# Projection phase: layer norm, transposes and modulation of the next chunk overlapped with the current chunk's Q/K/V work

A Trainium2 kernel in raw Bass, reviewed for correctness before it was run.

## The reference

~~~python
import numpy as np
import jax
import jax.numpy as jnp
def _softmax(x, axis=-1):
    return jax.nn.softmax(x, axis=axis)
def _gelu(x):
    return jax.nn.gelu(x, approximate=True)
def _silu(x):
    return jax.nn.silu(x)
def _sigmoid(x):
    return jax.nn.sigmoid(x)
def _layernorm(x, axis=-1, eps=1e-05):
    m = jnp.mean(x, axis=axis, keepdims=True)
    v = jnp.var(x, axis=axis, keepdims=True)
    return (x - m) / jnp.sqrt(v + eps)
def _scatter_add(tgt, idx, src, axis=0):
    return tgt.at[idx].add(src)
def _segment_sum(src, seg, n):
    return jax.ops.segment_sum(src, seg, n)
kernel_name = 'mk_adaln_d1_jaxref_r4_f0587b'
def setup_inputs(seed: int=0):
    np.random.seed(seed)
    _w = jnp.asarray
    def _L0_attn_setup():
        import jax, jax.numpy as jnp
        import numpy as np
        B, S, E, H, P = (2, 512, 256, 16, 512)
        HD = E // H
        key = jax.random.key(seed)
        ks = jax.random.split(key, 10)
        std = E ** (-0.5)
        x = jax.random.normal(ks[0], (B, S, E), jnp.float32)
        Wq = jax.random.normal(ks[1], (E, E), jnp.float32) * std
        Wk = jax.random.normal(ks[2], (E, E), jnp.float32) * std
        Wv = jax.random.normal(ks[3], (E, E), jnp.float32) * std
        Wo = jax.random.normal(ks[4], (E, E), jnp.float32) * std
        rel_key = jax.random.normal(ks[5], (P, HD), jnp.float32) * 0.02
        z = jnp.zeros((E,), jnp.float32)
        return {'x': x, 'Wq': Wq, 'bq': z, 'Wk': Wk, 'bk': z, 'Wv': Wv, 'bv': z, 'Wo': Wo, 'bo': z, 'rel_key': rel_key}
    _L0_attn_in = _L0_attn_setup()
    def _L0_ffn_setup():
        import jax, jax.numpy as jnp
        import numpy as np
        B, S, D, O, E, K = (2, 512, 256, 256, 8, 2)
        key = jax.random.key(seed)
        ks = jax.random.split(key, 6)
        def w(k, shape, fan_in):
            return jax.random.normal(k, shape, jnp.float32) * fan_in ** (-0.5)
        return {'x': jax.random.normal(ks[0], (B, S, D), jnp.float32), 'gate_w': w(ks[1], (E, D), D), 'gate_b': jnp.zeros((E,), jnp.float32), 'w1': w(ks[2], (E, D, O), D), 'b1': jnp.zeros((E, O), jnp.float32), 'w2': w(ks[3], (E, O, O), O), 'b2': jnp.zeros((E, O), jnp.float32), 'w3': w(ks[4], (E, O, O), O), 'b3': jnp.zeros((E, O), jnp.float32)}
    _L0_ffn_in = _L0_ffn_setup()
    _L0_c = _w((lambda *s: np.random.randn(*s).astype(np.float32) * 0.05)(4, 256))
    _L0_wmod = _w((lambda *s: np.random.randn(*s).astype(np.float32) * 0.05)(256, 6 * 256) * 256 ** (-0.5))
    _d = {'L0_attn_x': _L0_attn_in['x'], 'L0_attn_Wq': _L0_attn_in['Wq'], 'L0_attn_bq': _L0_attn_in['bq'], 'L0_attn_Wk': _L0_attn_in['Wk'], 'L0_attn_bk': _L0_attn_in['bk'], 'L0_attn_Wv': _L0_attn_in['Wv'], 'L0_attn_bv': _L0_attn_in['bv'], 'L0_attn_Wo': _L0_attn_in['Wo'], 'L0_attn_bo': _L0_attn_in['bo'], 'L0_attn_rel_key': _L0_attn_in['rel_key'], 'L0_ffn_gate_w': _L0_ffn_in['gate_w'], 'L0_ffn_gate_b': _L0_ffn_in['gate_b'], 'L0_ffn_w1': _L0_ffn_in['w1'], 'L0_ffn_b1': _L0_ffn_in['b1'], 'L0_ffn_w2': _L0_ffn_in['w2'], 'L0_ffn_b2': _L0_ffn_in['b2'], 'L0_ffn_w3': _L0_ffn_in['w3'], 'L0_ffn_b3': _L0_ffn_in['b3'], 'L0_c': _L0_c, 'L0_wmod': _L0_wmod}
    _x0 = _d['L0_attn_x']
    _d['L0_attn_x'] = jax.random.normal(jax.random.fold_in(jax.random.key(seed), 1), (4, 2048, 256), dtype=_x0.dtype)
    del _x0
    return _d
def reference(L0_attn_x, L0_attn_Wq, L0_attn_bq, L0_attn_Wk, L0_attn_bk, L0_attn_Wv, L0_attn_bv, L0_attn_Wo, L0_attn_bo, L0_attn_rel_key, L0_ffn_gate_w, L0_ffn_gate_b, L0_ffn_w1, L0_ffn_b1, L0_ffn_w2, L0_ffn_b2, L0_ffn_w3, L0_ffn_b3, L0_c, L0_wmod):
    def _L0_attn_ref(x, Wq, bq, Wk, bk, Wv, bv, Wo, bo, rel_key):
        import jax, jax.numpy as jnp
        import numpy as np
        B, S, E, H, P = (2, 512, 256, 16, 512)
        HD = E // H
        b, s, e = x.shape
        p, hd = rel_key.shape
        h = e // hd
        scale = hd ** (-0.5)
        def split_heads(t):
            return t.reshape(b, s, h, hd).transpose(0, 2, 1, 3)
        q = split_heads(x @ Wq + bq)
        k = split_heads(x @ Wk + bk)
        v = split_heads(x @ Wv + bv)
        scores = jnp.einsum('bhid,bhjd->bhij', q, k)
        rel = jnp.einsum('bhid,pd->bhip', q, rel_key)
        i = jnp.arange(s)[:, None]
        j = jnp.arange(s)[None, :]
        rel_idx = jnp.clip(j - i + p - 1, 0, p - 1)
        bias = jnp.take_along_axis(rel, jnp.broadcast_to(rel_idx[None, None], (b, h, s, s)), axis=3)
        causal = j <= i
        logits = jnp.where(causal[None, None], (scores + bias) * scale, -jnp.inf)
        attn = jax.nn.softmax(logits, axis=-1)
        out = jnp.einsum('bhij,bhjd->bhid', attn, v)
        out = out.transpose(0, 2, 1, 3).reshape(b, s, e)
        return out @ Wo + bo
    def _L0_ffn_ref(x, gate_w, gate_b, w1, b1, w2, b2, w3, b3):
        import jax, jax.numpy as jnp
        import numpy as np
        B, S, D, O, E, K = (2, 512, 256, 256, 8, 2)
        probs = jax.nn.softmax(x @ gate_w.T + gate_b, axis=-1)
        _, topi = jax.lax.top_k(probs, K)
        onehot = jax.nn.one_hot(topi, E, dtype=probs.dtype)
        cw = jnp.einsum('bske,bsk->bse', onehot, probs[..., :K])
        out = jnp.zeros(x.shape[:2] + (O,), x.dtype)
        for e in range(E):
            h = jax.nn.relu(x @ w1[e] + b1[e])
            h = jax.nn.relu(h @ w2[e] + b2[e])
            h = h @ w3[e] + b3[e]
            out = out + cw[..., e:e + 1] * h
        return out
    x = L0_attn_x
    mod = (_silu(L0_c) @ L0_wmod).reshape(L0_c.shape[0], 6, 1, -1)
    sa, ca, ga, sb, cb, gb = (mod[:, 0], mod[:, 1], mod[:, 2], mod[:, 3], mod[:, 4], mod[:, 5])
    ga = (2 * (ga >= 0) - 1) * jnp.maximum(jnp.abs(ga), 0.25)
    gb = (2 * (gb >= 0) - 1) * jnp.maximum(jnp.abs(gb), 0.25)
    h = _layernorm(x, axis=-1) * (1 + ca) + sa
    x = x + ga * _L0_attn_ref(h, L0_attn_Wq, L0_attn_bq, L0_attn_Wk, L0_attn_bk, L0_attn_Wv, L0_attn_bv, L0_attn_Wo, L0_attn_bo, L0_attn_rel_key)
    h = _layernorm(x, axis=-1) * (1 + cb) + sb
    x = x + gb * _L0_ffn_ref(h, L0_ffn_gate_w, L0_ffn_gate_b, L0_ffn_w1, L0_ffn_b1, L0_ffn_w2, L0_ffn_b2, L0_ffn_w3, L0_ffn_b3)
    return x
_drawn_inputs = setup_inputs
def setup_inputs(seed=0):
    import zlib
    import numpy as np
    out = dict(_drawn_inputs(seed))
    spreads = {'L0_attn_bq': (0.0, 2.0),
     'L0_attn_bk': (0.0, 2.0),
     'L0_attn_bv': (0.0, 0.305),
     'L0_attn_bo': (0.0, 0.323),
     'L0_ffn_gate_b': (0.0, 0.611),
     'L0_ffn_b1': (0.0, 2.0),
     'L0_ffn_b2': (0.0, 2.0),
     'L0_ffn_b3': (0.0, 0.8)}
    factors = {'L0_attn_rel_key': 53.731, 'L0_ffn_w1': 2.689}
    for name, (base, spread) in spreads.items():
        noise = np.random.default_rng([zlib.crc32(name.encode()), seed]).standard_normal(out[name].shape)
        drawn = base * np.exp(spread * noise) if base else spread * noise
        out[name] = jnp.asarray(drawn.astype(out[name].dtype))
    for name, factor in factors.items():
        out[name] = (out[name] * factor).astype(out[name].dtype)
    return out
~~~

## The kernel before

This version passed the check below.

Parts that the change does not touch are left out, as marked.

~~~python
from contextlib import ExitStack
import concourse.bass as bass
from concourse import mybir
ALU = mybir.AluOpType
ACT = mybir.ActivationFunctionType
AX = mybir.AxisListType
F32 = mybir.dt.float32
F16 = mybir.dt.float16
U32 = mybir.dt.uint32
B, S, E = 4, 2048, 256
H, D, W = 16, 16, 512
P = 128
NB = S // P
EH = E // P
HH = 8
CH = 512
CPB = S // CH
NX, TOP = 8, 2
G = 8
EPS = 1e-5
SCALE = D ** -0.5
KR = 4 * D + 1
NJ = W // P + 1
TAB = 760
TAB0 = 632
FARI = NJ
MASK = 30000.0
class PhaseMemory:
# ... lines 29 to 36 left out
    def sb(self, name, shape, dt=F32):
        return self.ctx.enter_context(self.nc.sbuf_tensor(f"{self.tag}_{name}", shape, dt))
    def ps(self, name, shape):
        return self.ctx.enter_context(self.nc.psum_tensor(f"{self.tag}_{name}", shape, F32))
    def sem(self, name):
        self.taken.append(self.nc.alloc_semaphore(name=f"{self.tag}_{name}"))
# ... lines 43 to 45 left out
def phase_modulation(nc, io, keep):
    with PhaseMemory(nc, "mod") as a:
# ... lines 48 to 69 left out
        with nc.Block() as block:
# ... lines 71 to 122 left out
            def _(act):
                act.wait_ge(loaded, 32)
                act.activation(e_c[:, :, :], cT[:, :, :], ACT.Exp, scale=-1.0).then_inc(act_exp, 1)
            @block.vector
            def _(dve):
# ... lines 128 to 136 left out
                link(dve.tensor_tensor(silu[:, :, :], cT[:, :, :], rec[:, :, :], ALU.mult))
                dve.tensor_copy(silu_b[:, :, :, :], silu[:, :, :].unsqueeze(3).broadcast_to([P, EH, B, P])).then_inc(silu_ready, 1)
                link(dve.tensor_scalar(relx[:, P:P + W], relT[:, :], relT[:, 0:1], None, ALU.subtract))
                dve.memset(relx[:, 0:P], 0.0)
                link(dve.tensor_copy(relx[:, P + W:], relx[:, P + W - 1:P + W].broadcast_to([D, TAB + 2 * G - P - W])))
                link(dve.tensor_copy(relh[:, :], relx[:, :]))
                dve.tensor_tensor(rell[:, :], relx[:, :], relh[:, :], ALU.subtract).then_inc(rel_ready, 1)
                dve.wait_ge(pool_step, 2)
                with nc.allow_low_precision("zeros and one one"):
# ... lines 146 to 164 left out
            def _(pe):
# ... lines 166 to 172 left out
                for b in range(B):
                    for k, kind in enumerate((2, 5)):
                        for eh in range(EH):
                            last = pe.matmul(pg[b][:, k, :], silu_b[:, eh, b, :],
                                             wmod[:, eh, kind * E:(kind + 1) * E],
                                             start=(eh == 0), stop=(eh == EH - 1))
                    last.then_inc(gate_ready, 1)
def inverse_root(dve, out, sd, ve, t1, t2, step, n):
    dve.reciprocal(t1, sd).then_inc(step, 1)
    dve.wait_ge(step, n + 1)
    dve.tensor_tensor(t2, t1, ve, ALU.mult).then_inc(step, 1)
    dve.wait_ge(step, n + 2)
    dve.scalar_tensor_tensor(out=t2, in0=t2, scalar=-0.5, in1=t1, op0=ALU.mult, op1=ALU.mult).then_inc(step, 1)
    dve.wait_ge(step, n + 3)
    dve.scalar_tensor_tensor(out=out, in0=t2, scalar=1.5, in1=t1, op0=ALU.add, op1=ALU.mult).then_inc(step, 1)
    dve.wait_ge(step, n + 4)
def phase_project(nc, io, keep):
    with PhaseMemory(nc, "prj") as a:
        JT = CH // P
        wq, wk, wv = (a.sb(n, [P, EH, E]) for n in ("wq", "wk", "wv"))
        bq, bk, r0, bkr = (a.sb(n, [P, EH]) for n in ("bq", "bk", "r0", "bkr"))
        bv = a.sb("bv", [P, E])
        x = a.sb("x", [P, 2, JT, E])
        stats = a.sb("stats", [P, 2, JT, 6])
        tick = a.sb("tick", [P, 1])
        mod_now = a.sb("mod_now", [P, 2, EH])
        mv = a.sb("mv", [P, 2, JT, 2])
        ve, sd, r1, r2, rstd = (a.sb(n, [P, 2, JT]) for n in ("ve", "sd", "r1", "r2", "rstd"))
        xn = a.sb("xn", [P, 2, JT, E])
        hT = a.sb("hT", [P, 2, EH, CH])
        qf = a.sb("qf", [P, 4, CH])
        hi = a.sb("hi", [P, 4, CH], F16)
        lo = a.sb("lo", [P, 4, CH], F16)
        vx = a.sb("vx", [P, JT, H, 2 * D])
        tp = [a.ps(f"tp{i}", [P, CH]) for i in range(EH)]
        qp = [a.ps(f"qp{i}", [P, CH]) for i in range(4)]
        vp = [a.ps(f"vp{i}", [P, 2, E]) for i in range(2)]
        weights, biases = a.sem("weights"), a.sem("biases")
        x_in = a.sems("x_in", 2)
        xn_done, tp_done, hT_done = (a.sems(n, 2) for n in ("xn_done", "tp_done", "hT_done"))
        ln_step, once = a.sem("ln_step"), a.sem("once")
        mod_set = a.sem("mod_set")
        var_done, sd_done = a.sems("var_done", 2), a.sems("sd_done", 2)
        LN = 6
        qp_done, qf_done, hi_done, lo_done, hi_out, lo_out = (
            a.sems(n, 4) for n in ("qp_done", "qf_done", "hi_done", "lo_done", "hi_out", "lo_out"))
        vp_done, vx_done, vx_out = (a.sems(n, 2) for n in ("vp_done", "vx_done", "vx_out"))
        xv = io["x"].rearrange("b (c j p) e -> (b c) p j e", j=JT, p=P)
        NI = B * CPB // 2
        with nc.Block() as block:
            def low(dve, it, n):
                dve.wait_ge(hi_done[n], it + 1)
                dve.wait_ge(lo_out[n], it * 16)
                dve.tensor_tensor(lo[:, n, :], qf[:, n, :], hi[:, n, :], ALU.subtract).then_inc(lo_done[n], 1)
            @block.gpsimd
            def _(pool):
                for w, name in ((wq, "wq"), (wk, "wk"), (wv, "wv")):
                    pool.dma_start(w[:, :, :], io[name].rearrange("(e p) n -> p e n", p=P)).then_inc(weights, 16)
                for w, name in ((bq, "bq"), (bk, "bk"), (r0, "r0")):
                    pool.dma_start(w[:, :], io[name]).then_inc(biases, 16)
                pool.dma_start(bv[:, :], io["bv"].partition_broadcast(P)).then_inc(biases, 16)
                with pool.Fori(0, NI) as t:
                    for s in range(2):
                        pool.wait_ge(xn_done[s], t)
                        pool.dma_start(x[:, s], xv[bass.ds(t * 2 + s, 1)].rearrange("o p j e -> p (o j) e")).then_inc(x_in[s], 16)
            @block.vector
            def _(dve):
                dve.memset(vx[:, :, :, D:], 1.0)
                dve.wait_ge(biases, 64)
                dve.tensor_tensor(bkr[:, :], bk[:, :], r0[:, :], ALU.add).then_inc(once, 1)
                dve.wait_ge(once, 1)
                with dve.Fori(0, NI) as t:
                    for s in range(2):
                        it = t * 2 + s
                        dve.wait_ge(x_in[s], t * 16 + 16)
                        for j in range(JT):
                            last = dve.bn_stats(stats[:, s, j, :], x[:, s, j, :])
                        last.then_inc(ln_step, 1)
                        dve.wait_ge(ln_step, it * LN + 1)
                        dve.memset(tick[:, :], 0.0)
                        for j in range(JT):
                            last = dve.bn_aggr(mv[:, s, j, :], stats[:, s, j, :])
                        last.then_inc(ln_step, 1)
                        dve.wait_ge(ln_step, it * LN + 2)
                        dve.tensor_scalar(ve[:, s, :], mv[:, s, :, 1], EPS, None, ALU.add).then_inc(var_done[s], 1)
                        dve.wait_ge(sd_done[s], t + 1)
                        inverse_root(dve, rstd[:, s, :], sd[:, s, :], ve[:, s, :], r1[:, s, :], r2[:, s, :], ln_step, it * LN + 2)
                        dve.wait_ge(tp_done[s], t)
                        for j in range(JT):
                            last = dve.tensor_scalar(xn[:, s, j, :], x[:, s, j, :], mv[:, s, j, 0:1], rstd[:, s, j:j + 1],
                                                     ALU.subtract, ALU.mult)
                        last.then_inc(xn_done[s], 1)
                        for n in range(4):
                            dve.wait_ge(qp_done[n], it + 1)
                            dve.wait_ge(lo_done[n], it)
                            bias = bq[:, n:n + 1] if n < 2 else bkr[:, n - 2:n - 1]
                            dve.tensor_scalar(qf[:, n, :], qp[n][:, :], bias, None, ALU.add).then_inc(qf_done[n], 1)
                            if n:
                                low(dve, it, n - 1)
                        low(dve, it, 3)
                        for n in range(2):
                            dve.wait_ge(vp_done[n], it + 1)
                            dve.wait_ge(vx_out[n], it * 16)
                            for j in range(2):
                                last = dve.tensor_tensor(vx[:, 2 * n + j, :, 0:D],
                                                         vp[n][:, j, :].rearrange("p (h d) -> p h d", d=D),
                                                         bv[:, :].rearrange("p (h d) -> p h d", d=D), ALU.add)
                            last.then_inc(vx_done[n], 1)
            @block.scalar
            def _(act):
                with act.Fori(0, B) as b:
                    for k, name in enumerate(("shift_a", "scale_a")):
                        act.activation(mod_now[:, k, :].unsqueeze(2), keep[name][:, :, bass.ds(b, 1)], ACT.Copy).then_inc(mod_set, 1)
                    act.wait_ge(mod_set, b * 2 + 2)
                    with act.Fori(0, CPB // 2) as u:
                        t = b * (CPB // 2) + u
                        for s in range(2):
                            it = t * 2 + s
                            act.wait_ge(var_done[s], t + 1)
                            act.activation(sd[:, s, :], ve[:, s, :], ACT.Sqrt).then_inc(sd_done[s], 1)
                            act.wait_ge(tp_done[s], t + 1)
                            act.wait_ge(vp_done[1], it - s)
                            for eh in range(EH):
                                last = act.activation(hT[:, s, eh, :], tp[eh][:, :], ACT.Identity,
                                                      bias=mod_now[:, 0, eh:eh + 1],
                                                      scale=mod_now[:, 1, eh:eh + 1])
                            last.then_inc(hT_done[s], 1)
                            for n in range(4):
                                act.wait_ge(qf_done[n], it + 1)
                                act.wait_ge(hi_out[n], it * 16)
                                act.wait_ge(lo_done[n], it)
                                act.activation(hi[:, n, :], qf[:, n, :], ACT.Copy).then_inc(hi_done[n], 1)
            @block.tensor
            def _(pe):
                pe.wait_ge(weights, 48)
                with pe.Fori(0, NI) as t:
                    for s in range(2):
                        it = t * 2 + s
                        pe.wait_ge(xn_done[s], t + 1)
                        pe.wait_ge(hT_done[1 - s], t + s)
                        for eh in range(EH):
                            for j in range(JT):
                                last = pe.transpose(tp[eh][:, j * P:(j + 1) * P], xn[:, s, j, eh * P:(eh + 1) * P],
                                                    keep["ident"][:, :])
                        last.then_inc(tp_done[s], 1)
                        pe.wait_ge(hT_done[s], t + 1)
                        for n in range(4):
                            w = wq if n < 2 else wk
                            pe.wait_ge(qf_done[n], it)
                            for eh in range(EH):
                                last = pe.matmul(qp[n][:, :], w[:, eh, (n % 2) * P:(n % 2 + 1) * P], hT[:, s, eh, :],
                                                 start=(eh == 0), stop=(eh == EH - 1))
                            last.then_inc(qp_done[n], 1)
                        for n in range(2):
                            pe.wait_ge(vx_done[n], it)
                            for j in range(2):
                                for eh in range(EH):
                                    last = pe.matmul(vp[n][:, j, :], hT[:, s, eh, (2 * n + j) * P:(2 * n + j + 1) * P],
                                                     wv[:, eh, :], start=(eh == 0), stop=(eh == EH - 1))
                            last.then_inc(vp_done[n], 1)
            @block.sync
            def _(sp):
                with sp.Fori(0, NI * 2) as it:
                    for n in range(4):
                        dst = io["s_q"] if n < 2 else io["s_k"]
                        for part, (buf, done, out) in enumerate(((hi, hi_done, hi_out), (lo, lo_done, lo_out))):
                            sp.wait_ge(done[n], it + 1)
                            sp.dma_start(dst[part, bass.ds(it * JT, JT), (n % 2) * P:(n % 2 + 1) * P, :].rearrange("i r t -> r i t"),
                                         buf[:, n, :].rearrange("p (i t) -> p i t", t=P)).then_inc(out[n], 16)
                    for n in range(2):
                        sp.wait_ge(vx_done[n], it + 1)
                        sp.dma_start(io["s_v"][bass.ds(it * JT + 2 * n, 2)].rearrange("i p h d -> p i (h d)"),
                                     vx[:, 2 * n:2 * n + 2, :, :].rearrange("p i h d -> p i (h d)")).then_inc(vx_out[n], 16)
                for n in range(4):
                    sp.wait_ge(hi_out[n], NI * 32)
                    sp.wait_ge(lo_out[n], NI * 32)
                for n in range(2):
                    sp.wait_ge(vx_out[n], NI * 32)
def phase_row_max(nc, io, keep):
    NG, Q, TW, NBUF = P // G, 4, 1024, 4
    NQ = NG // Q
    IA, IP = 3, TW // P
    parts = lambda i: 1 if i < IP else 2
    by_act = lambda i, g, p: i >= IA and p == 0 and (i >= IP or g % Q > 0)
    in_quad = lambda i: Q if i >= IP else Q - 1
    TBUF = (0, NBUF - 1)
    def tiles(i):
        row, k, groups, both = [], 0, [0] * NBUF, [0] * NBUF
        for s in range(2):
            for g in range(NG):
                if (s, g) == (1, Q):
                    row.append((0, "transpose", 0, TBUF[0], 0, both[TBUF[0]]))
                    both[TBUF[0]] += 1
                for p in range(parts(i)):
                    buf = k % NBUF
                    row.append((s, g, p, buf, groups[buf], both[buf]))
                    groups[buf], both[buf], k = groups[buf] + 1, both[buf] + 1, k + 1
        row.append((1, "transpose", 0, TBUF[1], 0, both[TBUF[1]]))
        return row
    in_pass = lambda i: 2 * NG * parts(i) // NBUF
    T = B // 2
    full = lambda i, t, tile: T * sum(map(in_pass, range(i))) + t * in_pass(i) + tile[4] + 1
    free = lambda i, t, tile: full(i, t, (0, 0, 0, 0, 0)) - 1 + (t + i * T) * (tile[3] in TBUF) + tile[5]
    stashed = lambda i, t, s, q: (t + (i - IA) * T) * NQ + s * (NQ // 2) + q // 2
    quads = lambda i, t, s, q: ((t + (i - IA) * T) * 2 + s) * NQ + q
    def order(eng, prepare=None, group=None, transposed=None):
        for i in range(NB):
            with eng.Fori(0, T) as t:
                u = t + i * T
                if prepare:
                    prepare(i, t, u)
                for tile in tiles(i):
                    if tile[1] == "transpose":
                        transposed and transposed(i, t, u, tile)
                    elif group:
                        group(i, t, u, tile)
    with PhaseMemory(nc, "max") as a:
        kA = a.sb("kA", [P, 2, EH, S], F16)
        qn = a.sb("qn", [P, 2, EH, P], F16)
        qe = a.sb("qe", [P, 2, EH, HH * P], F16)
        qbd = a.sb("qbd", [P, 2, EH, NG, HH, G], F16)
        qex = a.sb("qex", [P, 2, NG, H, G], F16)
        stash = a.sb("stash", [P, 2, Q, TW], F16)
# ... lines 396 to 404 left out
        with nc.Block() as block:
            @block.sync
            def _(sp):
                def prepare(i, t, u):
                    for s in range(2):
# ... lines 410 to 415 left out
                        blk = t * (2 * NB) + (s * NB + i)
                        sp.dma_start(qn[:, s], io["s_q"][0, bass.ds(blk, 1)].rearrange("o (e r) t -> r (o e) t", e=EH)).then_inc(q_in[s], 16)
                        for e in range(EH):
                            sp.dma_start(qe[:, s, e, :], io["s_q"][0, bass.ds(blk, 1), e * P:(e + 1) * P, :]
# ... lines 420 to 437 left out
            def _(pe):
# ... lines 439 to 460 left out
                def transposed(i, t, u, tile):
# ... lines 462 to 469 left out
                    pe.wait_ge(pa_free[n], free(i, t, tile))
                    pe.transpose(pa[0:NG, n, 0:P], mx[:, s, :], keep["ident"][:, :]).then_inc(tr_full[s], 1)
                order(pe, None, group, transposed)
            @block.scalar
            def _(act):
# ... lines 475 to 479 left out
                def group(i, t, u, tile):
                    s, g, p, n = tile[:4]
                    q, width = g // Q, min(TW, (i + 1) * P)
                    if by_act(i, g, p):
# ... lines 484 to 486 left out
                        act.wait_ge(pa_full[n], full(i, t, tile))
                        act.activation(stash[:, q % 2, r, 0:width], pa[:, n, 0:width], ACT.Copy).then_inc(pa_free[n], 1)
                    if (s, g, p) == (1, NG // 2, 0):
                        store(i, t, u, [x for x in tiles(i) if x[:2] == (0, "transpose")][0])
# ... lines 491 to 535 left out
def phase_far(nc, io, keep):
    NF = NB - FARI
    chunks = ((FARI, 8), (8, 12), (12, 16))
    steps = [(c, j, max(lo, j + NJ), hi) for c, (lo, hi) in enumerate(chunks) for j in range(hi - NJ)]
    NS = len(steps)
    with PhaseMemory(nc, "far") as a:
# ... lines 542 to 552 left out
        NIN = 10 * 16
        with nc.Block() as block:
            @block.sync
            def _(sp):
                with sp.Fori(0, B) as b:
                    with sp.Fori(0, 2) as w:
                        t = b * 2 + w
                        for s in range(2):
# ... lines 561 to 569 left out
                            sp.dma_start(qf[4 * D:KR, s].rearrange("d i h t -> d i (h t)"),
                                         io["s_m"][bass.ds(b * NB + FARI, NF), bass.ds(w * HH + 4 * s, 4), :]
                                         .rearrange("i h t -> i (h t)").unsqueeze(0)).then_inc(in_[s], 16)
                            sp.dma_start(vf[:, s].rearrange("p j h d -> p j (h d)"),
                                         io["s_v"][bass.ds(b * NB, NF), :, bass.ds(w * HH + 4 * s, 4), :]
                                         .rearrange("j p h d -> p j (h d)")).then_inc(in_[s], 16)
            @block.tensor
            def _(pe):
                pe.wait_ge(ones, 1)
                with pe.Fori(0, B * 2) as t:
                    for s in range(2):
# ... lines 581 to 594 left out
                        for k, (c, j, lo, hi) in enumerate(steps):
                            for r in range(2):
                                n = 2 * k + r
                                if n < 3:
                                    pe.wait_ge(p_full[(NS - 2 + (n + 1) // 2) % 3 if n < 2 else (NS - 1) % 3], v * (2 * NS // 3))
                                else:
                                    m = n - 3
# ... lines 602 to 612 left out
            def _(act):
                with act.Fori(0, B * 2) as t:
                    for s in range(2):
                        v = t * 2 + s
                        for k, (c, j, lo, hi) in enumerate(steps):
                            act.wait_ge(p_free[k % 3], v * (NS // 3) + k // 3)
                            for r in range(2):
                                n = 2 * k + r
                                act.wait_ge(s_full[n % 3], v * (2 * NS // 3) + n // 3 + 1)
                                act.activation(pt[:, k % 3, 2 * r:2 * r + 2, 0:(hi - lo) * P], ps[n % 3][:, :, 0:(hi - lo) * P],
                                               ACT.Exp, scale=SCALE).then_inc(p_full[k % 3], 1)
            @block.vector
            def _(dve):
                dve.memset(kf[4 * D:KR, :, :, :], -1.0).then_inc(ones, 1)
                with dve.Fori(0, B * 2) as t:
                    for s in range(2):
                        for c, (lo, hi) in enumerate(chunks):
# ... lines 630 to 632 left out
                            dve.wait_ge(of_out[buf], uses * 16)
                            dve.tensor_copy(of[:, buf, 0:hi - lo, :], po[buf][:, 0:hi - lo, :]).then_inc(po_free[buf], 1)
            @block.gpsimd
            def _(pool):
                with pool.Fori(0, B) as b:
                    with pool.Fori(0, 2) as w:
                        t = b * 2 + w
                        for s in range(2):
                            for c, (lo, hi) in enumerate(chunks):
                                buf, uses = (3 * s + c) % 2, t * 3 + (3 * s + c) // 2
                                pool.wait_ge(po_free[buf], uses + 1)
                                pool.dma_start(io["s_of"][bass.ds(b * NB + lo, hi - lo), bass.ds(w * 2 + s, 1), :, :]
                                               .rearrange("i o r t -> r (i o) t"),
                                               of[:, buf, 0:hi - lo, :]).then_inc(of_out[buf], 16)
                for buf in range(2):
                    pool.wait_ge(of_out[buf], B * 2 * 3 * 16)
def phase_near(nc, io, keep):
    NG = P // G
    with PhaseMemory(nc, "near") as a:
# ... lines 652 to 665 left out
        NIN = 8 * 16
        def levels(eng, body):
            for i in range(FARI):
                with eng.Fori(0, B // 2) as c:
# ... lines 670 to 677 left out
        with nc.Block() as block:
            @block.sync
            def _(sp):
                def body(c, i, nj, far, u, k):
                    for v in range(4):
# ... lines 683 to 697 left out
                        sp.dma_start(qs[4 * D:KR, v].rearrange("r h t -> r (h t)"),
                                     io["s_m"][bass.ds(blk, 1), s * HH:(s + 1) * HH, :].rearrange("o h t -> o (h t)")).then_inc(k_in[v], 16)
                        sp.dma_start(vn[:, v, 0:nj].rearrange("p j h d -> p j (h d)"),
                                     io["s_v"][bass.ds(blk - (nj - 1), nj), :, s * HH:(s + 1) * HH, :]
# ... lines 702 to 719 left out
            def _(dve):
                dve.memset(kn[4 * D:KR, :, :, :], -1.0).then_inc(ones, 1)
                def body(c, i, nj, far, u, k):
                    for v in range(4):
# ... lines 724 to 726 left out
                        if far:
                            dve.wait_ge(f_in[v], (u - FARI * (B // 2)) * 16 + 16)
                            dve.tensor_tensor(on[:, s], po[s][:, :, :], fo[:, v], ALU.add).then_inc(on_done[s], 1)
                        else:
                            dve.tensor_copy(on[:, s], po[s][:, :, :]).then_inc(on_done[s], 1)
                levels(dve, body)
            @block.scalar
            def _(act):
                def body(c, i, nj, far, u, k):
# ... lines 736 to 740 left out
                    for v in range(4):
                        for j in range(nj):
# ... lines 743 to 745 left out
                            act.activation(pt[:, n % 2].rearrange("p h (x t) -> p x h t", x=2), ps[n % 2][:, :, :, :],
                                           ACT.Exp, scale=SCALE).then_inc(p_full[n % 2], 1)
                        if v:
                            store(v - 1)
# ... lines 750 to 799 left out
def phase_ffn(nc, io, keep):
    JT = CH // P
    NK = B * CPB
    with PhaseMemory(nc, "ffn") as a:
# ... lines 804 to 855 left out
        NW = 9 * 16
        LN, RS = 6, 11
        NS = CPB * NX
        LAG = 2
        def order(eng, piece=None, step=None, piece_first=False):
            if piece:
                for n in range(NX):
                    piece(0, 0, 0, n)
            def batch(b, last):
                for k in range(NS + LAG):
                    prepare = piece and k < NS and not (last and k >= NS - NX)
# ... lines 867 to 876 left out
        with nc.Block() as block:
            @block.sync
            def _(sp):
# ... lines 880 to 888 left out
                def load(u, s):
                    it = u * 2 + s
                    sp.dma_start(x[:, s], xv[bass.ds(it, 1)].rearrange("o p j e -> p (o j) e")).then_inc(x_in[s], 16)
                    for j in range(JT):
                        sp.dma_start(heads[:, s, 4 * j:4 * j + 4], io["s_o"][bass.ds(it * JT + j, 1)].rearrange("i o r t -> r (i o) t")).then_inc(heads_in[s], 16)
                load(0, 0)
                load(0, 1)
# ... lines 896 to 907 left out
            def _(pool):
                pool.memset(wo[:, :, :], 0.0).then_inc(zeroed, 1)
                pool.wait_ge(once, 1)
                def piece(b, c, it, n):
                    s = c % 2
                    if n == 0:
                        if c == 0:
                            pool.tensor_copy(gbo_now[:, :, :], gbo[:, bass.ds(b, 1), :]).then_inc(gbo_set, 1)
                            pool.wait_ge(gbo_set, b + 1)
                        pool.wait_ge(x_in[s], (b * (CPB // 2) + c // 2) * 16 + 16)
                        pool.tensor_tensor(x[:, s], x[:, s], gbo_now[:, :, :].broadcast_to([P, JT, E]), ALU.add).then_inc(xb_done, 1)
                    if n == 7:
                        pool.wait_ge(out_sent[s], (b * (CPB // 2) + c // 2) * 16)
                        for m in range(2):
                            pool.wait_ge(wb_done[m], it + 1)
                            pool.tensor_tensor(base[:, s, 2 * m:2 * m + 2, :], wb[:, m], x1[:, 2 * m:2 * m + 2, :], ALU.add).then_inc(base_done[m], 1)
                def step(b, k):
                    if k < NS:
                        pool.wait_ge(p2_full[EH - 1], b * NS + max(k - 1, 0))
                        for eh in range(EH):
                            pool.wait_ge(h1_done[eh], b * NS + k + 1)
                            pool.tensor_tensor(h1_s[:, k % 2, 1, eh, :], h1_f[:, eh, :], h1_s[:, k % 2, 0, eh, :], ALU.subtract).then_inc(h1_split[eh], 1)
                    if k % NX != LAG - 1 or k < NX:
                        return
                    c = k // NX - 1
                    s, it, u = c % 2, b * CPB + c, b * (CPB // 2) + c // 2
                    if c == 0:
                        pool.tensor_copy(gb_now[:, :, :], keep["gates"][:, 1, bass.ds(b, 1), :]).then_inc(gb_set, 1)
                        pool.wait_ge(gb_set, b + 1)
                    for m in range(2):
                        pool.wait_ge(p3_free[m], it * NX + NX)
                    pool.tensor_tensor(y[:, s], y[:, s], gb_now[:, :, :].broadcast_to([P, JT, E]), ALU.mult).then_inc(out_done[s], 1)
                    pool.wait_ge(out_done[s], u * 2 + 1)
                    for m in range(2):
                        pool.wait_ge(base_done[m], it + 1)
                    pool.tensor_tensor(base[:, s], y[:, s], base[:, s], ALU.add).then_inc(out_done[s], 1)
                    pool.wait_ge(out_done[s], u * 2 + 2)
                    pool.dma_start(io["out"][bass.ds(b, 1), c * CH:(c + 1) * CH, :]
                                   .rearrange("o (j p) e -> p (o j) e", p=P), base[:, s]).then_inc(out_sent[s], 16)
                order(pool, piece, step, piece_first=True)
                for s in range(2):
                    pool.wait_ge(out_sent[s], NK // 2 * 16)
            @block.vector
            def _(dve):
                dve.wait_ge(weights, NW)
                dve.tensor_tensor(gbo[:, :, :], keep["gates"][:, 0, :, :], bo[:, :].unsqueeze(1).broadcast_to([P, B, E]), ALU.mult).then_inc(once, 1)
                for e in range(NX):
                    dve.wait_ge(w_hi, e + 1)
                    dve.tensor_tensor(w_s[:, 1, e], w_f[:, e % 2], w_s[:, 0, e], ALU.subtract).then_inc(w_split, 1)
                wide = lambda t: t.unsqueeze(2).broadcast_to([P, JT, NX])
                gate = lambda kind, b: keep["gates"][:, kind, bass.ds(b, 1), :].broadcast_to([P, 2, E])
                def normalise_heads(b, c, it, half):
# ... lines 960 to 965 left out
                    for n in range(2):
                        j = 2 * half + n
                        dve.wait_ge(rec_done[n], it * 2 + half + 1)
                        dve.tensor_tensor(nrm[:, j], heads[:, s, 4 * j:4 * j + 4, :], rec[:, n], ALU.mult).then_inc(nrm_done[n], 1)
                def residual_and_norm(b, c, it):
                    s = c % 2
                    for m in range(2):
                        dve.wait_ge(wo_full[m], it + 1)
                        dve.tensor_tensor(att[:, m], halves(px[m]), gate(0, b), ALU.mult).then_inc(att_done[m], 1)
                    dve.wait_ge(xb_done, it + 1)
                    for m in range(2):
# ... lines 977 to 982 left out
                    for j in range(JT):
                        last = dve.bn_stats(stats[:, j, :], x1[:, j, :])
                    last.then_inc(ln_step, 1)
                    dve.wait_ge(ln_step, it * LN + 1)
                    dve.memset(tick[:, :], 0.0)
                    for j in range(JT):
                        last = dve.bn_aggr(mv[:, j, :], stats[:, j, :])
                    last.then_inc(ln_step, 1)
                    dve.wait_ge(ln_step, it * LN + 2)
                    dve.tensor_scalar(ve[:, :], mv[:, :, 1], EPS, None, ALU.add).then_inc(var_done, 1)
                    dve.wait_ge(sd_done, it + 1)
                    inverse_root(dve, rstd[:, :], sd[:, :], ve[:, :], r1[:, :], r2[:, :], ln_step, it * LN + 2)
                    for j in range(JT):
                        last = dve.tensor_scalar(xn[:, j, :], x1[:, j, :], mv[:, j, 0:1], rstd[:, j:j + 1],
                                                 ALU.subtract, ALU.mult)
                    last.then_inc(xn_done, 1)
                def route(b, c, it):
                    n = [0]
# ... lines 1001 to 1007 left out
                    link(dve.reduce_max(mxs[:, :], lg[:, :, :], AX.X))
                    dve.tensor_tensor(sh[:, :, :], lg[:, :, :], wide(mxs[:, :]), ALU.subtract).then_inc(sh_done, 1)
                    dve.wait_ge(ex_done, it + 1)
                    link(dve.reduce_sum(sums[:, :], ex[:, :, :], AX.X))
# ... lines 1012 to 1026 left out
                    link(dve.tensor_tensor(g2[:, :, :], o2[:, :, :], wide(pr[:, :, 1]), ALU.mult))
                    dve.tensor_tensor(cw[:, c % 2], g1[:, :, :], g2[:, :, :], ALU.add).then_inc(cw_done, 1)
                    link(dve.memset(tick[:, :], 0.0))
                    assert n[0] == RS
                def piece(b, c, it, n):
# ... lines 1032 to 1037 left out
                    if n == 5:
                        dve.wait_ge(hT_done, it + 1)
                        dve.tensor_tensor(hT_s[:, c % 2, 1], hT[:, c % 2], hT_s[:, c % 2, 0], ALU.subtract).then_inc(hT_split, 1)
                    if n == 7:
                        for m in range(2):
                            dve.wait_ge(bp_full[m], it + 1)
                            dve.wait_ge(base_done[m], it)
                            dve.tensor_tensor(wb[:, m], halves(px[m]), gate(1, b), ALU.mult).then_inc(wb_done[m], 1)
                def step(b, k):
                    if 1 <= k <= NS:
                        dve.wait_ge(p3_full[1], b * NS + max(k - LAG, 0))
                        n = k - 1
                        for eh in range(EH):
                            dve.wait_ge(h2_done[eh], b * NS + n + 1)
                            dve.tensor_tensor(h2_s[:, n % 2, 1, eh, :], h2_f[:, eh, :], h2_s[:, n % 2, 0, eh, :], ALU.subtract).then_inc(h2_split[eh], 1)
                    k -= LAG
                    if k < 0:
# ... lines 1055 to 1057 left out
                    if e == 0:
                        dve.wait_ge(out_done[s], (b * (CPB // 2) + c // 2) * 2)
                        dve.wait_ge(cw_done, b * CPB + c + 1)
                    for m in range(2):
                        if e:
# ... lines 1063 to 1074 left out
            def _(act):
                for e in range(NX):
                    act.wait_ge(w_in[e % 2], (e // 2 + 1) * 5 * 16)
                    act.activation(w_s[:, 0, e], w_f[:, e % 2], ACT.Copy).then_inc(w_hi, 1)
                def relu(hi, whole, src, bias, full, split, done, b, k):
                    for eh in range(EH):
                        act.wait_ge(full[eh], b * NS + k + 1)
                        act.activation(hi[:, k % 2, 0, eh, :], src[eh][:, :], ACT.Relu, bias=bias[:, k % NX, eh:eh + 1])
                        act.wait_ge(split[eh], b * NS + k)
                        act.activation(whole[:, eh, :], src[eh][:, :], ACT.Relu,
                                       bias=bias[:, k % NX, eh:eh + 1]).then_inc(done[eh], 1)
                def piece(b, c, it, n):
                    if n == 3:
# ... lines 1088 to 1116 left out
            def _(pe):
                pe.wait_ge(weights, NW)
                PARTS = ((0, 0), (0, 1), (1, 0))
# ... lines 1120 to 1196 left out
SCRATCH = {
# ... lines 1198 to 1205 left out
KEEP = {
# ... lines 1207 to 1213 left out
def adaln_moe_layer(nc, **io):
    for name, (shape, dt) in SCRATCH.items():
        io[name] = nc.dram_tensor(name, shape, dt).ap()
    with ExitStack() as ctx:
        keep = {name: ctx.enter_context(nc.sbuf_tensor(name, shape, dt)) for name, (shape, dt) in KEEP.items()}
# ... lines 1219 to 1224 left out
def kernel(**inputs):
# ... lines 1226 to 1246 left out
    for name, v in laid.items():
        v = _np.ascontiguousarray(v)
        arrays[f"in_{name}"] = v
        io[name] = nc.dram_tensor(f"in_{name}", v.shape, _mybir.dt.from_np(v.dtype), kind="ExternalInput").ap()
    io["out"] = nc.dram_tensor("out_0", (B, S, E), _mybir.dt.from_np(_np.dtype("float32")), kind="ExternalOutput").ap()
# ... lines 1252 to 1255 left out
~~~

## The change

The projection phase handled each 512-token chunk from layer norm to V on every engine before starting the next one. The new version pipelines this by one chunk. A shared `order` helper issues an `ahead` stage for chunk 0, and then a `main` stage per chunk that places the next chunk's `ahead` work at a chosen point on the vector, scalar and tensor engines. The loop now runs over batches with four chunks unrolled, and the last batch is peeled so that nothing is prepared past the end.

~~~diff
--- before.py
+++ after.py
@@ -217,123 +217,153 @@
         qp_done, qf_done, hi_done, lo_done, hi_out, lo_out = (
             a.sems(n, 4) for n in ("qp_done", "qf_done", "hi_done", "lo_done", "hi_out", "lo_out"))
         vp_done, vx_done, vx_out = (a.sems(n, 2) for n in ("vp_done", "vx_done", "vx_out"))
         xv = io["x"].rearrange("b (c j p) e -> (b c) p j e", j=JT, p=P)
-        NI = B * CPB // 2
+        NK = B * CPB
+        def order(eng, ahead, main):
+            def batch(b, last):
+                for c in range(CPB):
+                    it = b * CPB + c
+                    following = (b, c + 1, it + 1) if c + 1 < CPB else (b + 1, 0, it + 1)
+                    main(b, c, it, None if last and c == CPB - 1 else following)
+            ahead(0, 0, 0)
+            with eng.Fori(0, B - 1) as b:
+                batch(b, False)
+            batch(B - 1, True)
+        slot_use = lambda b, c: b * (CPB // 2) + c // 2
         with nc.Block() as block:
-            def low(dve, it, n):
-                dve.wait_ge(hi_done[n], it + 1)
-                dve.wait_ge(lo_out[n], it * 16)
-                dve.tensor_tensor(lo[:, n, :], qf[:, n, :], hi[:, n, :], ALU.subtract).then_inc(lo_done[n], 1)
             @block.gpsimd
             def _(pool):
                 for w, name in ((wq, "wq"), (wk, "wk"), (wv, "wv")):
                     pool.dma_start(w[:, :, :], io[name].rearrange("(e p) n -> p e n", p=P)).then_inc(weights, 16)
                 for w, name in ((bq, "bq"), (bk, "bk"), (r0, "r0")):
                     pool.dma_start(w[:, :], io[name]).then_inc(biases, 16)
                 pool.dma_start(bv[:, :], io["bv"].partition_broadcast(P)).then_inc(biases, 16)
-                with pool.Fori(0, NI) as t:
+                with pool.Fori(0, NK // 2) as t:
                     for s in range(2):
                         pool.wait_ge(xn_done[s], t)
                         pool.dma_start(x[:, s], xv[bass.ds(t * 2 + s, 1)].rearrange("o p j e -> p (o j) e")).then_inc(x_in[s], 16)
             @block.vector
             def _(dve):
                 dve.memset(vx[:, :, :, D:], 1.0)
+                def ahead(b, c, it):
+                    s, u = c % 2, slot_use(b, c)
+                    dve.wait_ge(x_in[s], u * 16 + 16)
+                    for j in range(JT):
+                        last = dve.bn_stats(stats[:, s, j, :], x[:, s, j, :])
+                    last.then_inc(ln_step, 1)
+                    dve.wait_ge(ln_step, it * LN + 1)
+                    dve.memset(tick[:, :], 0.0)
+                    for j in range(JT):
+                        last = dve.bn_aggr(mv[:, s, j, :], stats[:, s, j, :])
+                    last.then_inc(ln_step, 1)
+                    dve.wait_ge(ln_step, it * LN + 2)
+                    dve.tensor_scalar(ve[:, s, :], mv[:, s, :, 1], EPS, None, ALU.add).then_inc(var_done[s], 1)
+                    dve.wait_ge(sd_done[s], u + 1)
+                    inverse_root(dve, rstd[:, s, :], sd[:, s, :], ve[:, s, :], r1[:, s, :], r2[:, s, :], ln_step, it * LN + 2)
+                    dve.wait_ge(tp_done[s], u)
+                    for j in range(JT):
+                        last = dve.tensor_scalar(xn[:, s, j, :], x[:, s, j, :], mv[:, s, j, 0:1], rstd[:, s, j:j + 1],
+                                                 ALU.subtract, ALU.mult)
+                    last.then_inc(xn_done[s], 1)
+                def low(it, n):
+                    dve.wait_ge(hi_done[n], it + 1)
+                    dve.wait_ge(lo_out[n], it * 16)
+                    dve.tensor_tensor(lo[:, n, :], qf[:, n, :], hi[:, n, :], ALU.subtract).then_inc(lo_done[n], 1)
+                def main(b, c, it, following):
+                    for n in range(4):
+                        dve.wait_ge(qp_done[n], it + 1)
+                        dve.wait_ge(lo_done[n], it)
+                        bias = bq[:, n:n + 1] if n < 2 else bkr[:, n - 2:n - 1]
+                        dve.tensor_scalar(qf[:, n, :], qp[n][:, :], bias, None, ALU.add).then_inc(qf_done[n], 1)
+                        if n:
+                            low(it, n - 1)
+                        elif following:
+                            ahead(*following)
+                    low(it, 3)
+                    for n in range(2):
+                        dve.wait_ge(vp_done[n], it + 1)
+                        dve.wait_ge(vx_out[n], it * 16)
+                        for j in range(2):
+                            last = dve.tensor_tensor(vx[:, 2 * n + j, :, 0:D],
+                                                     vp[n][:, j, :].rearrange("p (h d) -> p h d", d=D),
+                                                     bv[:, :].rearrange("p (h d) -> p h d", d=D), ALU.add)
+                        last.then_inc(vx_done[n], 1)
                 dve.wait_ge(biases, 64)
                 dve.tensor_tensor(bkr[:, :], bk[:, :], r0[:, :], ALU.add).then_inc(once, 1)
                 dve.wait_ge(once, 1)
-                with dve.Fori(0, NI) as t:
-                    for s in range(2):
-                        it = t * 2 + s
-                        dve.wait_ge(x_in[s], t * 16 + 16)
-                        for j in range(JT):
-                            last = dve.bn_stats(stats[:, s, j, :], x[:, s, j, :])
-                        last.then_inc(ln_step, 1)
-                        dve.wait_ge(ln_step, it * LN + 1)
-                        dve.memset(tick[:, :], 0.0)
-                        for j in range(JT):
-                            last = dve.bn_aggr(mv[:, s, j, :], stats[:, s, j, :])
-                        last.then_inc(ln_step, 1)
-                        dve.wait_ge(ln_step, it * LN + 2)
-                        dve.tensor_scalar(ve[:, s, :], mv[:, s, :, 1], EPS, None, ALU.add).then_inc(var_done[s], 1)
-                        dve.wait_ge(sd_done[s], t + 1)
-                        inverse_root(dve, rstd[:, s, :], sd[:, s, :], ve[:, s, :], r1[:, s, :], r2[:, s, :], ln_step, it * LN + 2)
-                        dve.wait_ge(tp_done[s], t)
-                        for j in range(JT):
-                            last = dve.tensor_scalar(xn[:, s, j, :], x[:, s, j, :], mv[:, s, j, 0:1], rstd[:, s, j:j + 1],
-                                                     ALU.subtract, ALU.mult)
-                        last.then_inc(xn_done[s], 1)
-                        for n in range(4):
-                            dve.wait_ge(qp_done[n], it + 1)
-                            dve.wait_ge(lo_done[n], it)
-                            bias = bq[:, n:n + 1] if n < 2 else bkr[:, n - 2:n - 1]
-                            dve.tensor_scalar(qf[:, n, :], qp[n][:, :], bias, None, ALU.add).then_inc(qf_done[n], 1)
-                            if n:
-                                low(dve, it, n - 1)
-                        low(dve, it, 3)
-                        for n in range(2):
-                            dve.wait_ge(vp_done[n], it + 1)
-                            dve.wait_ge(vx_out[n], it * 16)
-                            for j in range(2):
-                                last = dve.tensor_tensor(vx[:, 2 * n + j, :, 0:D],
-                                                         vp[n][:, j, :].rearrange("p (h d) -> p h d", d=D),
-                                                         bv[:, :].rearrange("p (h d) -> p h d", d=D), ALU.add)
-                            last.then_inc(vx_done[n], 1)
+                order(dve, ahead, main)
             @block.scalar
             def _(act):
-                with act.Fori(0, B) as b:
-                    for k, name in enumerate(("shift_a", "scale_a")):
-                        act.activation(mod_now[:, k, :].unsqueeze(2), keep[name][:, :, bass.ds(b, 1)], ACT.Copy).then_inc(mod_set, 1)
-                    act.wait_ge(mod_set, b * 2 + 2)
-                    with act.Fori(0, CPB // 2) as u:
-                        t = b * (CPB // 2) + u
-                        for s in range(2):
-                            it = t * 2 + s
-                            act.wait_ge(var_done[s], t + 1)
-                            act.activation(sd[:, s, :], ve[:, s, :], ACT.Sqrt).then_inc(sd_done[s], 1)
-                            act.wait_ge(tp_done[s], t + 1)
-                            act.wait_ge(vp_done[1], it - s)
-                            for eh in range(EH):
-                                last = act.activation(hT[:, s, eh, :], tp[eh][:, :], ACT.Identity,
-                                                      bias=mod_now[:, 0, eh:eh + 1],
-                                                      scale=mod_now[:, 1, eh:eh + 1])
-                            last.then_inc(hT_done[s], 1)
-                            for n in range(4):
-                                act.wait_ge(qf_done[n], it + 1)
-                                act.wait_ge(hi_out[n], it * 16)
-                                act.wait_ge(lo_done[n], it)
-                                act.activation(hi[:, n, :], qf[:, n, :], ACT.Copy).then_inc(hi_done[n], 1)
+                def root(b, c, it):
+                    s, u = c % 2, slot_use(b, c)
+                    act.wait_ge(var_done[s], u + 1)
+                    act.activation(sd[:, s, :], ve[:, s, :], ACT.Sqrt).then_inc(sd_done[s], 1)
+                def modulate(b, c, it):
+                    s, u = c % 2, slot_use(b, c)
+                    if c == 0:
+                        for k, name in enumerate(("shift_a", "scale_a")):
+                            act.activation(mod_now[:, k, :].unsqueeze(2), keep[name][:, :, bass.ds(b, 1)], ACT.Copy).then_inc(mod_set, 1)
+                        act.wait_ge(mod_set, b * 2 + 2)
+                    act.wait_ge(tp_done[s], u + 1)
+                    for eh in range(EH):
+                        last = act.activation(hT[:, s, eh, :], tp[eh][:, :], ACT.Identity,
+                                              bias=mod_now[:, 0, eh:eh + 1],
+                                              scale=mod_now[:, 1, eh:eh + 1])
+                    last.then_inc(hT_done[s], 1)
+                def ahead(b, c, it):
+                    root(b, c, it)
+                    modulate(b, c, it)
+                def split(it, n):
+                    act.wait_ge(qf_done[n], it + 1)
+                    act.wait_ge(hi_out[n], it * 16)
+                    act.wait_ge(lo_done[n], it)
+                    act.activation(hi[:, n, :], qf[:, n, :], ACT.Copy).then_inc(hi_done[n], 1)
+                def main(b, c, it, following):
+                    split(it, 0)
+                    if following:
+                        root(*following)
+                    for n in range(1, 4):
+                        split(it, n)
+                    if following:
+                        act.wait_ge(vp_done[1], it)
+                        modulate(*following)
+                order(act, ahead, main)
             @block.tensor
             def _(pe):
                 pe.wait_ge(weights, 48)
-                with pe.Fori(0, NI) as t:
-                    for s in range(2):
-                        it = t * 2 + s
-                        pe.wait_ge(xn_done[s], t + 1)
-                        pe.wait_ge(hT_done[1 - s], t + s)
+                def ahead(b, c, it):
+                    s, u = c % 2, slot_use(b, c)
+                    pe.wait_ge(xn_done[s], u + 1)
+                    pe.wait_ge(hT_done[1 - s], u + s)
+                    for eh in range(EH):
+                        for j in range(JT):
+                            last = pe.transpose(tp[eh][:, j * P:(j + 1) * P], xn[:, s, j, eh * P:(eh + 1) * P],
+                                                keep["ident"][:, :])
+                    last.then_inc(tp_done[s], 1)
+                def main(b, c, it, following):
+                    s, u = c % 2, slot_use(b, c)
+                    pe.wait_ge(hT_done[s], u + 1)
+                    for n in range(4):
+                        w = wq if n < 2 else wk
+                        pe.wait_ge(qf_done[n], it)
                         for eh in range(EH):
-                            for j in range(JT):
-                                last = pe.transpose(tp[eh][:, j * P:(j + 1) * P], xn[:, s, j, eh * P:(eh + 1) * P],
-                                                    keep["ident"][:, :])
-                        last.then_inc(tp_done[s], 1)
-                        pe.wait_ge(hT_done[s], t + 1)
-                        for n in range(4):
-                            w = wq if n < 2 else wk
-                            pe.wait_ge(qf_done[n], it)
+                            last = pe.matmul(qp[n][:, :], w[:, eh, (n % 2) * P:(n % 2 + 1) * P], hT[:, s, eh, :],
+                                             start=(eh == 0), stop=(eh == EH - 1))
+                        last.then_inc(qp_done[n], 1)
+                    if following:
+                        ahead(*following)
+                    for n in range(2):
+                        pe.wait_ge(vx_done[n], it)
+                        for j in range(2):
                             for eh in range(EH):
-                                last = pe.matmul(qp[n][:, :], w[:, eh, (n % 2) * P:(n % 2 + 1) * P], hT[:, s, eh, :],
-                                                 start=(eh == 0), stop=(eh == EH - 1))
-                            last.then_inc(qp_done[n], 1)
-                        for n in range(2):
-                            pe.wait_ge(vx_done[n], it)
-                            for j in range(2):
-                                for eh in range(EH):
-                                    last = pe.matmul(vp[n][:, j, :], hT[:, s, eh, (2 * n + j) * P:(2 * n + j + 1) * P],
-                                                     wv[:, eh, :], start=(eh == 0), stop=(eh == EH - 1))
-                            last.then_inc(vp_done[n], 1)
+                                last = pe.matmul(vp[n][:, j, :], hT[:, s, eh, (2 * n + j) * P:(2 * n + j + 1) * P],
+                                                 wv[:, eh, :], start=(eh == 0), stop=(eh == EH - 1))
+                        last.then_inc(vp_done[n], 1)
+                order(pe, ahead, main)
             @block.sync
             def _(sp):
-                with sp.Fori(0, NI * 2) as it:
+                with sp.Fori(0, NK) as it:
                     for n in range(4):
                         dst = io["s_q"] if n < 2 else io["s_k"]
                         for part, (buf, done, out) in enumerate(((hi, hi_done, hi_out), (lo, lo_done, lo_out))):
                             sp.wait_ge(done[n], it + 1)
@@ -343,12 +373,12 @@
                         sp.wait_ge(vx_done[n], it + 1)
                         sp.dma_start(io["s_v"][bass.ds(it * JT + 2 * n, 2)].rearrange("i p h d -> p i (h d)"),
                                      vx[:, 2 * n:2 * n + 2, :, :].rearrange("p i h d -> p i (h d)")).then_inc(vx_out[n], 16)
                 for n in range(4):
-                    sp.wait_ge(hi_out[n], NI * 32)
-                    sp.wait_ge(lo_out[n], NI * 32)
+                    sp.wait_ge(hi_out[n], NK * 16)
+                    sp.wait_ge(lo_out[n], NK * 16)
                 for n in range(2):
-                    sp.wait_ge(vx_out[n], NI * 32)
+                    sp.wait_ge(vx_out[n], NK * 16)
 def phase_row_max(nc, io, keep):
     NG, Q, TW, NBUF = P // G, 4, 1024, 4
     NQ = NG // Q
     IA, IP = 3, TW // P
~~~

## The check

The check is the build for the chip, then a run in the instruction-level simulator with its race detector on. The run must end, and the outputs must be finite and agree with the reference within bounds. The ways it can end:

A. it passes
B. a data race: two accesses to the same memory (SBUF, PSUM or DRAM) that nothing orders, a PSUM bank conflict among them
C. a semaphore race: a wait that different increments can meet, or an increment or clear that is not ordered with a wait and can change what the wait sees
D. deadlock or hang: instructions wait on each other for ever, whether the build finds the cycle, the simulator stops, or the run times out
E. NaN or inf turns up in an output or on the way
F. wrong values: finite, but they differ from the reference by more than the check allows
G. a read of memory that was never written or still holds another tile's data, or an access out of bounds
H. the build refuses the kernel: no space, an operand or instruction that the hardware rules do not allow, or a check of the builder such as low-precision accumulation
I. the chip stops the program with an error

## The review, before the run

**Trip structure.** `order` emits `ahead(0, 0, 0)`, three trips of `batch(b, False)`, and then `batch(3, True)`. `following` covers chunks 1 to 15 once each and is `None` only after chunk 15. `bass.ds(b, 1)` sees at most 2 + 1 = 3, inside `B`. `slot_use` gives 0,0,1,1 in batch 0 and 2b + c//2 in general, which is the earlier `t`.

**hT (least trusted place).** The scalar engine writes `hT[s']` for chunk it+1 during `main(it)`. The slot's last readers are the Q/K and V matmuls of chunk it−1. `act.wait_ge(vp_done[1], it)` needs `it` increments, so V of chunks 0..it−1 is done, and the tensor engine runs in order. The old `it - s` asked for one increment more than needed on even chunks. The new bound is exact. V matmuls of chunk `it`, still to run, read the other slot.

**tp banks.** `pe.wait_ge(hT_done[1 - s], u + s)` for c = 0,1,2,3 requires 2b, 2b+1, 2b+1 and 2b+2. Each is exactly the previous chunk's evacuation. `main` has already waited for that same value through `hT_done[s]`, so transposes cannot meet a scalar-engine read of the bank.

**xn, x, stats, ve, sd.** All are indexed by slot.
- `xn[s]` is rewritten after `tp_done[s] >= u`, the transposes of the slot's previous use.
- `x[s]` is refilled after `xn_done[s] >= t`.
- `sd[s]` is rewritten after `var_done[s] >= u+1`. The vector engine signals that after its earlier reciprocal was waited for through `ln_step`.
- `ln_step` gains 2 + 4 = 6 per `ahead` in chunk order, so `it * LN + n` stays exact up to 96.

**mod_now.** It is overwritten in the last chunk of a batch, after that chunk's four `split` calls. Those wait on `qf_done`, which follows `qp_done`, which follows that chunk's `hT_done`. The old values therefore have no reader left. `mod_set` reaches 2b+2 per batch.

**qf, hi, lo, vx, qp, vp.** These keep their old waits with `it`.
- `qf[n]` is rewritten after `lo_done[n] >= it`, and that subtraction had already waited for the scalar copy.
- `hi[n]` waits for both the DMA and the subtraction.
- The next store on each output semaphore cannot be issued before the previous one has landed, so no count mixes two DMAs.
- Final waits of `NK * 16` = 256 equal the old `NI * 32`.

**Deadlock.** Within `main(it)`:
- The vector engine writes `qf[0]`, then needs `sd_done` for it+1.
- The scalar engine reaches `root` after `split(it, 0)`, which needs only `qf_done[0]`, `hi_out[0] >= it*16` and `lo_done[0] >= it`. All three are already available or in flight.
- The tensor engine's four Q/K products need only `qf_done[n] >= it` from the previous chunk. Its `ahead` then waits for `xn_done`, which the vector engine signals before `qf[1]`.
- V products wait for `vx_done[n] >= it`, from the previous chunk.
- `modulate` waits for transposes issued before those V products.

Every edge points to earlier program order, so there is no cycle. At start-up, `hT_done[1] >= 0` and `vp_done[1] >= 0` pass at once. The sync queue takes hi/lo 0..3 and then V, in the order in which they are produced.

**PSUM.** Two `tp`, four `qp` and two `vp` tensors of 2 KiB fill eight banks, as before. In `vp[n]` the j=1 `start` clears flags only after the j=0 group has closed, so the Trainium skill's PSUM page rule on two open groups in one bank is kept.

**Build.** No allocation changed, and no `NI` remains in the phase. Affine expressions of `b` in waits are of the kind the FFN phase already emits in larger number. Register use from the fourfold unrolling is the one point that the shown code cannot fully settle.

**Numerics.** Operations, dtypes and accumulation order are unchanged.

Chances: A 88%, B 3%, C 2%, D 3%, E 0.5%, F 1%, G 0.5%, H 1.5%, I 0.5%.

Forecast: A

## The result

The version passed the check.

## Why

The pass shows that the build accepted the kernel, that the simulated run ended without a reported race, and that the outputs agreed with the reference. No line-by-line trace or earlier failing try is shown. The reasons below come from the code, and the altered variants are not run.

**The handshake in `main`.** On the vector engine, `ahead(*following)` stands after `qf[0]` and before `qf[1]`, and waits with `dve.wait_ge(sd_done[s], u + 1)`. On the scalar engine, `root(*following)` stands after `split(it, 0)` and before `split(it, 1)`. The root therefore needs only `qf[0]` of the current chunk, which the vector engine has already issued.

Had `root` been placed after `split(it, 1)`, the scalar engine would wait there for `qf_done[1]`. The vector engine issues that only after `ahead`, and `ahead` would wait for the root that comes later on the scalar engine. That is a deadlock (not run).

**Transposes and V.** The tensor engine issues all four Q/K products, then `ahead`, then V. Besides `hT_done[s] >= u + 1` for their own input, the Q/K products wait only on `qf_done[n] >= it`, from the previous chunk. The transposes wait on `pe.wait_ge(xn_done[s], u + 1)`, with `s` and `u` computed from the following chunk. With `u` in place of `u + 1`, a transpose could read `xn` while it is being written (not run).

**hT.** Chunk it+1 overwrites the slot read by chunk it−1. `act.wait_ge(vp_done[1], it)` counts V of chunks 0 to it−1. The order is also implied: `modulate` follows `split(it, 3)`, which needs `qf_done[3] >= it + 1`, hence the Q/K products of chunk `it`. Those come after V of chunk it−1 on the tensor engine, whose matmuls complete in program order by the Trainium skill's TensorE page.

**tp.** The transposes of the following chunk overwrite both `tp` banks. `main` has already waited for `hT_done[s] >= u + 1`, which marks the evacuation of the current chunk. The wait `hT_done[1 - s], u + s` inside `ahead` asks for the same value.

**mod_now.** The copies for batch b+1 follow the four `split` calls of chunk 3 in batch b. Those imply that the modulation of chunk 3 has finished. `act.wait_ge(mod_set, b * 2 + 2)`, where `b` is the batch being copied, then guards the new reads.

**The end.** The input queue loads each slot `NK // 2` = 8 times, so `x_in[s]` ends at 128. `None if last and c == CPB - 1` stops preparation after chunk 15. Without it, and if the build let the scalar engine's `bass.ds(4, 1)` through, the vector engine would wait for 8 · 16 + 16 = 144 and never proceed (not run).

**Counts and numerics.** `ln_step` gains six per chunk in order, 96 in all. Each output semaphore ends at 16 · 16 = 256, the value of the final waits. Operations, dtypes and accumulation order are unchanged.

The evidence does not settle how much time the overlap saves, nor how much register room the unrolled loops leave. It shows only that the build accepted them.

## On a chip

The pass does not show the speed gained or how the engines interleave at real clock rates. The Trainium skill's VectorE page warns that dense completion increments from several engines can deadlock on trn2, and this phase increments semaphores from the instructions of three compute engines (vector, scalar and tensor), besides its DMA completions; nothing shown tests that on a chip.

## The review in hindsight

The forecast was right. The deciding step was the deadlock paragraph: it placed `root` after `split(it, 0)`, `ahead` before `qf[1]`, and the transposes before V, and matched the waits it named to increments already reachable. The trip count, showing `following` to be `None` only after chunk 15, closed the end of the run.

Two points could be tighter. It named `hT` the least trusted place and rested on "The new bound is exact". The count is correct, but `split(it, 3)` already implies that order, so a smaller number there would not by itself have exposed the buffer. The placement of `root` was the more fragile spot.

The sentence "Every edge points to earlier program order, so there is no cycle" is also loose. Program order exists within one engine, so the claim needs the cross-engine chain. The lines above it supply most of that chain, but they say the Q/K products "need only" `qf_done[n] >= it` and leave out their wait on `hT_done[s] >= u + 1`, which the scalar engine meets in the previous chunk's `modulate`.

## What to carry to other kernels

When work for the next trip moves into the current one, list for each engine what stands before and after the moved block, then follow every wait across engines to an increment that does not depend on the waiter's later code. Recompute slot and use count from the trip the moved work belongs to. Check that the last trip prepares nothing, since a wait on an input that is never loaded cannot end. Before calling a wait the guard of a buffer, see whether another chain already implies it.
